# A change to a kernel

A Trainium2 kernel in raw Bass. Each change is traced through the code before it is run; then its result is given, and at the end why.

## The inputs

The reference program's inputs, by name, type and shape:

~~~text
L0_attn_x: float32 [8, 512, 128]
L0_attn_w_q: float32 [128, 1024]
L0_attn_w_kv: float32 [128, 2048]
L0_attn_w_out: float32 [1024, 128]
L0_attn_b_out: float32 [128]
L0_attn_sort_w: float32 [1, 12, 128, 64]
L0_ffn_attn_nw: float32 [128]
L0_ffn_attn_nb: float32 [128]
L0_ffn_wg: float32 [128, 8]
L0_ffn_inter_w: float32 [8, 128, 512]
L0_ffn_inter_b: float32 [8, 512]
L0_ffn_output_w: float32 [8, 512, 128]
L0_ffn_output_b: float32 [8, 128]
L0_ffn_res_inter_w: float32 [128, 512]
L0_ffn_res_inter_b: float32 [512]
L0_ffn_res_output_w: float32 [512, 128]
L0_ffn_res_output_b: float32 [128]
L0_ffn_res_coef: float32 [128, 2]
~~~

## The kernel

This version passes the check below. Parts that the changes do not touch are left out, as marked.

~~~python
from contextlib import ExitStack
import concourse.bass as bass
from concourse import mybir
F32 = mybir.dt.float32
BF16 = mybir.dt.bfloat16
I32 = mybir.dt.int32
ALU = mybir.AluOpType
ACT = mybir.ActivationFunctionType
AX_X = mybir.AxisListType.X
P = 128
TILES = 32
D = 128
# ... lines 13 to 17 left out
W = 8
SEQ = BUCKETS * W
TURNS = 4
TOK = 2 * SEQ
CHUNKS = 4
UNITS = 16
GROUPS = 8
# ... lines 25 to 27 left out
HALF = 32
# ... lines 29 to 36 left out
VEC = ROW_NB + 1
OUT_OF_SEQUENCE = -1.0e30
PART = TILES // TURNS
ROW = D + 4
BLOCK = PART * ROW
# ... lines 42 to 53 stand in the diff
    nc.vector.tensor_scalar(mean, a, 0.5, None, ALU.mult)
# ... lines 55 to 74 stand in the diff
              ("softmax", 9): ("ffn norm", "rows")}
def plan(chunks, following):
    def four(name, c):
        return [(name, c, n) for n in range(4)]
    steps = []
    for c in chunks:
        if c == CHUNKS - 1 and not following:
            out, u = ("out", c - 1), 4 * c
            steps += [("scores", u), out + (0,), ("softmax", u), ("scores", u + 1), out + (1,), ("to keys", u),
                      ("softmax", u + 1), ("scores", u + 2), ("values", u), ("to keys", u + 1),
                      ("softmax", u + 2), ("scores", u + 3), ("values", u + 1), ("to keys", u + 2),
                      ("softmax", u + 3), ("values", u + 2), ("to keys", u + 3), ("values", u + 3)]
            continue
        nxt = c + 1 if c + 1 < CHUNKS else 0
        if nxt:
            early = [four("v", nxt), four("k", nxt) + [("rt", nxt)], four("kn", nxt)[:2] + four("vr", nxt)[:2], four("kn", nxt)[2:] + four("vr", nxt)[2:]]
        else:
            early = [four("v", 0), [("feats", g) for g in range(3)] + [("logits", 0), ("logits", 1)], four("k", 0)[:2],
                     four("k", 0)[2:]]
        for k in range(4):
            u, jobs = 4 * c + k, early[k]
            steps.append(("scores", u))
            if k:
                h = len(jobs) // 2
                steps += jobs[:h] + [("to keys", u - 1)] + jobs[h:h + 1] + [("softmax", u)] + jobs[h + 1:]
                steps.append(("values", u - 1))
            elif c:
                steps += [("out", c - 1, 0), ("out", c - 1, 1), ("softmax", u)] + jobs
            else:
                steps += jobs[:2] + [("softmax", u)] + jobs[2:]
            if k == 1 and not nxt:
                steps.append(("R",))
        q = four("q", nxt)
        steps += q[:2] + [("to keys", u)] + q[2:]
# ... lines 109 to 122 stand in the diff
        self.base, self.it, self.per_turn = base, it, per_turn
        self.count = {"full": 0, "act": 0, "dve": 0}
        self.nth = {}
        for job in self.order:
            who = EMPTIED_BY[job[0]]
            self.nth[job] = (self.count["full"], self.count[who])
            self.count["full"] += 1
# ... lines 130 to 133 left out
    def total(self):
        return {k: self.base[k] + self.count[k] for k in self.base}
def attention_block(nc, ctx, x_sb, ident, vecs, w_gate, base_dram, A):
    def sb(name, cols, dt=F32):
        return ctx.enter_context(nc.sbuf_tensor(name, [P, cols], dt))
    def psum(name, cols):
        return ctx.enter_context(nc.psum_tensor(name, [P, cols], F32))
    def sem(name):
        return ctx.enter_context(nc.semaphore(name))
    w_qkv = sb("w_qkv", 3 * 1024)
# ... lines 144 to 150 stand in the diff
    r_t = sb("r_t", 4 * P)
    v_nat = sb("v_nat", W * 256)
    k_nat = sb("k_nat", W * 256)
    v_re = sb("v_re", W * 256)
    feats_t = v_re
    k_t = sb("k_t", 2 * TOK)
    keys_t = sb("keys_t", 2 * 16 * P)
    keys_loc = sb("keys_loc", 4 * PAD)
    q_diag = sb("q_diag", 4 * TOK)
    vals = [sb(f"vals{i}", 16 * 256) for i in range(2)]
    att_t = sb("att_t", 2 * TOK)
# ... lines 162 to 167 left out
    mask_loc = sb("mask_loc", WIDE)
    edge = sb("edge", GROUPS * 24)
    shifted = sb("shifted", GROUPS * 24)
    probs = sb("probs", GROUPS * 24)
    p_wide = sb("p_wide", GROUPS * P)
# ... lines 173 to 182 stand in the diff
    ps_o = psum("ps_o", 512)
    x_loaded = [sem(f"x_loaded{i}") for i in range(TURNS)]
    w_qkv_loaded = sem("w_qkv_loaded")
    sort_loaded = sem("sort_loaded")
    out_loaded = sem("out_loaded")
# ... lines 188 to 192 left out
    ffn_var = sem("ffn_var")
    ffn_root = sem("ffn_root")
    y_ready = sem("y_ready")
    base_ready = sem("base_ready")
    base_stored = sem("base_stored")
# ... lines 198 to 207 stand in the diff
    work_act = sem("work_act")
    work_dve = sem("work_dve")
    r_link = sem("r_link")
    r_exped = sem("r_exped")
    r_ready = sem("r_ready")
# ... lines 213 to 225 left out
    p_ready = sem("p_ready")
    p_spread = sem("p_spread")
    p_spread_dve = sem("p_spread_dve")
    e_full = sem("e_full")
    e_done = sem("e_done")
# ... lines 231 to 236 stand in the diff
    FIRST, TURN, LAST = first_plan(), plan(range(CHUNKS), True), plan(range(CHUNKS), False)
    before_first = {"full": 0, "act": 0, "dve": 0}
    before_turns = Banks(FIRST, before_first).total()
    per_turn = Banks(TURN, before_first).count
    def first_banks():
        return Banks(FIRST, before_first)
    def turn_banks(it):
        return Banks(TURN, before_turns, it, per_turn)
    def last_banks():
        return Banks(LAST, {k: before_turns[k] + (TURNS - 1) * per_turn[k] for k in per_turn})
    def spread(engine, u, g0, g1):
# ... lines 248 to 254 left out
        return engine.tensor_tensor(p_wide[:, g0 * n:g1 * n].rearrange("p (a m b) -> p a m b", m=shape[1], b=shape[2]),
                                    view(probs, 0, P, g0 * k, src), view(m[0], 0, P, 0, m[1]), ALU.mult)
    def full(eng, banks, job):
        eng.wait_ge(work_full, banks.value("full", banks.nth[job][0] + 1))
    def emptied(eng, banks, job):
        who = EMPTIED_BY[job[0]]
        eng.wait_ge(work_act if who == "act" else work_dve, banks.value(who, banks.nth[job][1] + 1))
    def bank(banks, job):
        o = banks.nth[job][0] % 2 * 512
        return work[:, o:o + 512]
    block = ctx.enter_context(nc.Block())
    @block.sync
    def _(sp):
        xd = A["x"].rearrange("b (t p) d -> p (b t) d", p=P)
        def load_x(i):
            sp.dma_start(xg[:, PART * i:PART * (i + 1), :], xd[:, PART * i:PART * (i + 1), :]).then_inc(x_loaded[i], 16)
# ... lines 271 to 278 left out
        sp.dma_start(bias_out[:, :], A["b_out"].rearrange("(a d) -> a d", a=1).to_broadcast([P, D])).then_inc(out_loaded, 16)
# ... lines 280 to 287 left out
        def local_values(banks):
            emptied(sp, banks, ("v", 0, 3))
            for b in range(2):
                for g in range(GROUPS):
# ... lines 292 to 294 left out
                    sp.dma_start(view(vals[0], lo * W, (hi - lo) * W, (b * GROUPS + g) * 256, [[1, 256]]),
                                 view(v_nat, src + lo, hi - lo, 0, [[256, W], [1, 256]])).then_inc(loc_loaded, 16)
        def turn(it, banks, following):
            for c in range(1, CHUNKS):
                emptied(sp, banks, ("v", c, 3))
                for g in range(16):
                    sp.dma_start(view(vals[c % 2], 0, 64, g * 256, [[1, 256]]),
                                 view(v_nat, 8 * g, 8, 0, [[256, W], [1, 256]])).then_inc(own_loaded, 16)
# ... lines 303 to 308 left out
                for g in range(16):
                    sp.dma_start(view(vals[c % 2], 64, 64, g * 256, [[1, 256]]),
                                 view(v_re, 8 * g, 8, 0, [[256, W], [1, 256]])).then_inc(mixed_loaded, 16)
            if following:
                local_values(banks)
        sp.wait_ge(consts_ready, 1)
        local_values(first_banks())
        with sp.Fori(0, TURNS - 1) as it:
            turn(it, turn_banks(it), True)
        turn(TURNS - 1, last_banks(), False)
        sp.wait_ge(base_stored, 32 * TURNS)
        sp.wait_ge(ffn_loaded, 96)
    @block.gpsimd
    def _(pool):
# ... lines 323 to 327 left out
        link(nc.gpsimd.memset(ident[:, :], 0.0))
        nc.gpsimd.affine_select(out=ident[:, :], in_=ident[:, :], compare_op=ALU.not_equal, fill=1.0,
                                base=0, pattern=[[-1, P]], channel_multiplier=1).then_inc(ident_ready, 1)
        nc.gpsimd.memset(x_sb[:, 0:BLOCK], 0.0)
        link(nc.gpsimd.memset(view(x_sb, 0, P, BLOCK + D, [[ROW, TILES], [1, ROW - D]]), 0.0))
        nc.gpsimd.iota(view(x_sb, 0, P, BLOCK + D, [[ROW, TILES]]).bitcast(I32), pattern=[[P, TILES]], base=0,
                       channel_multiplier=1)
        nc.gpsimd.memset(vals[0][:, :], 0.0)
# ... lines 336 to 341 left out
        for p0 in range(0, P, HALF):
            half = p0 // (2 * HALF)
            for m, buckets, a in ((mask_half, 1, 0), (mask_sort, 1, 4 * half),
                                         (mask_half_loc, 3, half), (mask_loc, 3, 4 * half)):
# ... lines 346 to 351 left out
            if half == 0:
                v = edge[p0:p0 + HALF, 0:W]
                link(nc.gpsimd.affine_select(out=v, in_=v, compare_op=ALU.is_ge, fill=OUT_OF_SEQUENCE,
                                             base=-W, pattern=[[0, W]], channel_multiplier=1))
            else:
                v = edge[p0:p0 + HALF, 7 * 24:7 * 24 + W]
# ... lines 358 to 373 stand in the diff
                    if h:
                        pool.wait_ge(base_stored, it * 32 + 16 * h)
                    nc.gpsimd.tensor_tensor(base_tmp[:, :].rearrange("p (t d) -> p t d", d=D), x_tiles(it, 4 * h, 4),
                                            y_tmp[:, h * 512:h * 512 + 512].rearrange("p (t d) -> p t d", d=D),
                                            ALU.add).then_inc(base_ready, 1)
                elif step[0] == "softmax":
# ... lines 380 to 384 left out
                        pool.wait_ge(base_stored, it * 32 + 32)
                    spread(nc.gpsimd, u, 0, POOL_GROUPS).then_inc(p_spread, 1)
        with pool.Fori(0, TURNS - 1) as it:
            turn(it, TURN, turn_banks(it))
# ... lines 389 to 414 stand in the diff
                    g = step[1]
                    empty(step, feats_t[:, g * 512:g * 512 + 512], bank(banks, step))
                elif kind == "R":
                    emptied(act, banks, ("logits", 1))
                    nc.scalar.activation(r_exp[:, :], r_exp[:, :], ACT.Exp).then_inc(r_exped, 1)
                elif kind == "v":
                    c, n = step[1:]
                    if n == 0:
                        if c == 1:
                            act.wait_ge(loc_loaded, it * 256 + 256)
                        elif steps is not FIRST:
                            act.wait_ge(own_loaded, it * 768 + 256 * ((c - 1) % CHUNKS))
                    empty(step, v_nat[:, n * 512:n * 512 + 512], bank(banks, step))
                elif kind == "k":
# ... lines 429 to 433 left out
                    empty(step, k_t[:, n * 512:n * 512 + 512] if c else keys_loc[:, o:o + SEQ], bank(banks, step))
                elif kind == "rt":
                    empty(step, r_t[:, :], bank(banks, step))
                elif kind == "q":
                    c, n = step[1:]
                    full(act, banks, step)
                    src = bank(banks, step)
                    for j in range(2):
                        ins = nc.scalar.copy(view(q_diag, 64 * j, 64, n * 1024 + j * HALF, [[64, 2 * GROUPS], [1, HALF]]),
                                             src[64 * j:64 * j + 64, :].rearrange("p (g q) -> p g q", q=HALF))
                    ins.then_inc(work_act, 1)
                elif kind == "kn":
                    c, n = step[1:]
                    empty(step, k_nat[:, n * 512:n * 512 + 512], bank(banks, step))
                elif kind == "vr":
# ... lines 449 to 451 left out
                    empty(step, view(v_re, 0, P, n * 64, [[256, W], [1, 64]]),
                          bank(banks, step).rearrange("p (t d) -> p t d", t=W))
                elif kind == "softmax":
# ... lines 455 to 459 left out
                elif kind == "to keys":
# ... lines 461 to 463 left out
                    nc.scalar.copy(p_t[u % 2][0:n, :], ps_e[0:n, :]).then_inc(e_done, 1)
                elif kind == "values":
                    u = step[1]
                    c, pp, b = u // 4, u // 2 % 2, u % 2
                    if u % 4 == 0 and c:
# ... lines 469 to 481 stand in the diff
    @block.vector
    def _(dve):
        done = [0]
        def link(ins):
# ... lines 486 to 504 stand in the diff
        def turn(it, steps, banks):
# ... lines 506 to 512 stand in the diff
            def sort_matrix():
                lw = [bank(banks, ("logits", g))[:, 0:(b - a) * 64].rearrange("p (h v) -> p h v", v=BUCKETS)
                      for g, (a, b) in enumerate(hs)]
                full(dve, banks, ("logits", 0))
                nc.vector.tensor_reduce(rmax[:, 0:8], lw[0], AX_X, ALU.max)
                full(dve, banks, ("logits", 1))
                rlink(0, nc.vector.tensor_reduce(rmax[:, 8:12], lw[1], AX_X, ALU.max))
                rlink(1, nc.vector.tensor_scalar(rmax, rmax, 0.0, None, ALU.max))
                for g, (a, b) in enumerate(hs):
                    nc.vector.scalar_tensor_tensor(
                        r_exp[:, a * 64:b * 64].rearrange("p (h v) -> p h v", v=BUCKETS), lw[g], 0.0,
                        view(rstat, 0, P, a, [[1, b - a], [0, BUCKETS]]), ALU.max, ALU.subtract).then_inc(work_dve, 1)
                dve.wait_ge(r_exped, it + 2)
                re3 = r_exp[:, :].rearrange("p (h v) -> p h v", v=BUCKETS)
                rlink(2, nc.vector.tensor_reduce(rsum, re3, AX_X, ALU.add))
                rlink(3, nc.vector.reciprocal(rinv, rsum))
                for b in range(2):
                    nc.vector.tensor_tensor(
                        view(r_blk, 64 * b, 64, 64 * b, [[P, SORT_HEADS], [1, 64]]),
                        view(r_exp, 64 * b, 64, 0, [[64, SORT_HEADS], [1, 64]]),
                        view(rstat, 64 * b, 64, 32, [[1, SORT_HEADS], [0, 64]]), ALU.mult).then_inc(r_ready, 1)
            def shifted_scores(u):
# ... lines 535 to 537 left out
                if u < 4:
                    wide = s_masked[:, :]
                    masked = wide.rearrange("p (g k) -> p g k", g=GROUPS)
                    scores = view(ps_s, 0, P, 0, [[P, GROUPS], [1, HALF_WIDE]])
                    mask = view(mask_half_loc, 0, P, 0, [[0, GROUPS], [1, HALF_WIDE]])
                    src, dst = wide.rearrange("p (g m k) -> p g k m", g=GROUPS, k=24), sv3
                else:
                    wide = s_masked[:, 0:GROUPS * 64]
                    masked = wide.rearrange("p (g s k) -> p g s k", g=GROUPS, s=2)
                    scores = view(ps_s, 0, P, 0, [[P, GROUPS], [HALF, 2], [1, HALF]])
                    mask = view(mask_half, 0, P, 0, [[0, GROUPS], [0, 2], [1, HALF]])
                    src, dst = wide.rearrange("p (a u t) -> p a t u", u=HALF // W, t=W), sv.rearrange("p (a t) -> p a t", t=W)
# ... lines 550 to 552 left out
                nc.vector.tensor_reduce(dst, src, AX_X, ALU.add).then_inc(picked, 1)
                dve.wait_ge(picked, it * UNITS + (u + 1))
                if u < 4:
                    nc.vector.tensor_tensor(sv, sv, edge[:, :], ALU.add).then_inc(edge_done, 1)
# ... lines 557 to 559 left out
                nc.vector.tensor_tensor(sv3, sv3, view(stat, 0, P, 0, [[1, GROUPS], [0, k]]),
                                        ALU.subtract).then_inc(shifted_ready, 1)
            def probabilities(u):
# ... lines 563 to 565 left out
                nc.vector.tensor_reduce(stat[:, GROUPS:2 * GROUPS], sv3, AX_X, ALU.add).then_inc(sum_done, 1)
# ... lines 567 to 571 left out
                nc.vector.tensor_tensor(probs[:, 0:GROUPS * k].rearrange("p (g k) -> p g k", k=k), sv3,
                                        view(stat, 0, P, 2 * GROUPS, [[1, GROUPS], [0, k]]), ALU.mult).then_inc(p_ready, 1)
# ... lines 574 to 578 left out
            def norm_link(ins):
                norm_links[0] += 1
                ins.then_inc(norm_chain, 1)
                dve.wait_ge(norm_chain, it * NORM_LINKS + norm_links[0])
            def ffn_norm(part):
                def x(t):
                    return x_sb[:, bass.ds(it * BLOCK + t * ROW, D)]
# ... lines 586 to 611 stand in the diff
                    probabilities(step[1])
                elif step[0] == "own keys":
                    emptied(dve, banks, ("k", step[1], 3))
                    nc.vector.tensor_copy(view(keys_t, 0, P, 0, [[P, 32], [1, 64]]),
                                          k_t[:, :].rearrange("p (g k) -> p g k", k=64)).then_inc(keys_copied, 1)
                elif step[0] == "kr":
                    c, n = step[1:]
                    pp, half = divmod(n, 2)
                    full(dve, banks, step)
# ... lines 621 to 645 stand in the diff
    @block.tensor
# ... lines 647 to 658 stand in the diff
                n = banks.nth[job][0]
                if n >= 2:
                    emptied(pe, banks, banks.order[n - 2])
                elif n == 0 and steps is not FIRST:
                    pe.wait_ge(work_act, banks.value("act", 0))
                    pe.wait_ge(work_dve, banks.value("dve", 0))
                return bank(banks, job)
            def scores(u):
                c, pp, b = u // 4, u // 2 % 2, u % 2
                if u == 0:
                    pe.wait_ge(work_act, banks.value("act", 0))
                elif u % 4 == 0:
                    emptied(pe, banks, ("q", c, 3))
                    emptied(pe, banks, ("kr", c, 3))
# ... lines 673 to 675 left out
                for g in range(GROUPS):
                    for half in range(2):
                        if c == 0:
                            n = HALF_WIDE
                            keys = view(keys_loc, 0, P, (pp * 2 + b) * PAD + g * 64 + half * 3 * W, [[1, n]])
                        else:
                            n = 64
                            keys = view(keys_t, 0, P, (pp * 16 + b * 8 + g) * P + half * HALF, [[64, 2], [1, HALF]])
                        o = (pp * 16 + b * 8 + g) * P + half * 64
                        last = nc.tensor.matmul(ps_s[64 * half:64 * half + 64, g * P:g * P + n], q_diag[:, o:o + 64], keys,
                                                start=True, stop=True)
                last.then_inc(s_full, 1)
            def to_keys(u):
# ... lines 689 to 693 left out
                for g in range(GROUPS):
                    last = nc.tensor.transpose(ps_e[0:n, g * P:g * P + P], p_wide[:, g * n:g * n + n], ident[:, :])
                last.then_inc(e_full, 1)
            def values(u):
# ... lines 698 to 707 left out
                for g in range(GROUPS):
                    for j in range(2):
                        o = (b * GROUPS + g) * 256 + (2 * pp + j) * 64
                        p = p_t[u % 2][0:n, g * P:(g + 1) * P].rearrange("k (h j q) -> k j h q", h=2, j=2)
                        last = nc.tensor.matmul(ps_o[64 * j:64 * j + 64, g * 64:g * 64 + 64], vals[c % 2][0:n, o:o + 64],
                                                p[:, j], start=True, stop=True)
                last.then_inc(o_full, 1)
            for step in steps:
                kind = step[0]
                if kind == "scores":
                    scores(step[1])
                elif kind == "to keys":
                    to_keys(step[1])
                elif kind == "values":
                    values(step[1])
                elif kind == "feats":
                    g = step[1]
                    if g == 0:
                        pe.wait_ge(xsum_ready, it + 2)
                    w = free_bank(step)
                    for h in range(4):
                        for part in range(2):
                            o = part * 1024 + (LOCAL_HEADS + 4 * g + h) * 64
# ... lines 731 to 736 stand in the diff
                        pe.wait_ge(sort_loaded, 16)
                    w = free_bank(step)
                    emptied(pe, banks, ("feats", 2))
                    for h in range((8, 4)[g]):
                        hh = 8 * g + h
                        last = nc.tensor.matmul(w[:, h * 64:h * 64 + 64], feats_t[:, hh * P:hh * P + P],
                                                sort_w[:, hh * 64:hh * 64 + 64], start=True, stop=True)
                    last.then_inc(work_full, 1)
# ... lines 745 to 751 stand in the diff
                                                w_qkv[:, 2048 + c * 256:2048 + c * 256 + 256], start=True, stop=True)
                    last.then_inc(work_full, 1)
                elif kind in ("q", "k"):
                    c, n = step[1:]
                    pp, b = divmod(n, 2)
                    o = (1024 if kind == "k" else 0) + (2 * c + pp) * P
                    nc.tensor.matmul(free_bank(step), w_qkv[:, o:o + P], xn_cur[:, b * SEQ:(b + 1) * SEQ],
                                     start=True, stop=True).then_inc(work_full, 1)
                elif kind == "rt":
# ... lines 761 to 763 left out
                    w = free_bank(step)
                    for h in range(4):
                        hh = 4 * (c - 1) + h
                        last = nc.tensor.transpose(w[:, h * P:h * P + P], r_blk[:, hh * P:hh * P + P], ident[:, :])
                    last.then_inc(work_full, 1)
                elif kind == "kn":
                    c, n = step[1:]
                    if n == 0:
                        emptied(pe, banks, ("k", c, 3))
                    w = free_bank(step)
                    for t in range(2):
                        for pp in range(2):
                            last = nc.tensor.transpose(w[:, t * 256 + pp * P:t * 256 + pp * P + P],
                                                       view(k_t, 0, P, pp * TOK + 2 * n + t, [[W, P]]), ident[:, :])
                    last.then_inc(work_full, 1)
                elif kind == "vr":
                    c, h = step[1:]
                    if h == 0:
                        emptied(pe, banks, ("rt", c))
                    nc.tensor.matmul(free_bank(step), r_t[:, h * P:h * P + P], view(v_nat, 0, P, h * 64, [[256, W], [1, 64]]),
                                     start=True, stop=True).then_inc(work_full, 1)
                elif kind == "kr":
                    c, n = step[1:]
                    pp, half = divmod(n, 2)
                    if n == 0:
                        emptied(pe, banks, ("kn", c, 3))
                    w = free_bank(step)
                    for t in range(4):
                        for j in range(2):
                            h = 2 * pp + j
                            o = (4 * half + t) * 256 + h * 64
                            last = nc.tensor.matmul(w[64 * j:64 * j + 64, t * P:t * P + P], k_nat[:, o:o + 64],
                                                    r_t[:, h * P:h * P + P], start=True, stop=True)
                    last.then_inc(work_full, 1)
                elif kind == "out":
# ... lines 799 to 801 left out
                    w = free_bank(step)
                    for t in range(4):
                        for pp in range(2):
                            o = pp * TOK + (4 * n + t) * P
                            last = nc.tensor.matmul(w[:, t * P:t * P + P], att_t[:, o:o + P],
                                                    w_out[:, (2 * c + pp) * D:(2 * c + pp) * D + D],
                                                    start=(pp == 0), stop=(pp == 1))
                    last.then_inc(work_full, 1)
        pe.wait_ge(ident_ready, 1)
        for n in range(2):
            transposed(n)
# ... lines 813 to 823 stand in the diff
        turn(TURNS - 1, LAST, last_banks())
def feed_forward_block(nc, ctx, x_sb, ident, vecs, w_gate, base_dram, A, out):
    def sb(name, cols, dt=F32):
        return ctx.enter_context(nc.sbuf_tensor(name, [P, cols], dt))
    def psum(name, cols):
        return ctx.enter_context(nc.psum_tensor(name, [P, cols], F32))
    def sem(name):
        return ctx.enter_context(nc.semaphore(name))
    E = EXPERTS
    CH = INTER // P
    SLOTS = E * CAP
    TOKENS = TILES * P
# ... lines 836 to 838 left out
    y = sb("y", PART * D)
    a_t = sb("a_t", TOKENS)
    blank = sb("blank", SLOTS // P * ROW)
# ... lines 842 to 848 left out
    before = sb("before", P, BF16)
# ... lines 850 to 852 left out
    spare = sb("spare", TILES)
    bn = sb("bn_b", 6 * PART)
    ln_small = sb("ln_small_b", 5 * PART)
    gates = sb("gates", TILES * (E + 2))
    work1 = sb("work1", TILES * E)
    work2 = sb("work2", TILES * E)
    chosen = sb("chosen", TILES * E)
    chosen_bf = sb("chosen_bf", TILES * E, BF16)
    s = {n: sb(n, TILES) for n in ("gmax", "cmax", "gsum", "csum", "top", "first", "slot", "kept", "lost", "share")}
    slot_i = sb("slot_i", TILES, I32)
# ... lines 863 to 865 left out
    xe_all = sb("xe_all", E * CAP // P * ROW)
# ... lines 867 to 869 left out
    disp = nc.dram_tensor("disp", (SLOTS + TOKENS, ROW), F32, kind="Internal").ap()
# ... lines 871 to 884 left out
    var_ready = sem("var_ready_b")
    root_ready = sem("root_ready_b")
    y_ready = sem("y_ready")
# ... lines 888 to 911 left out
    xt_done = sem("xt_done_b")
# ... lines 913 to 928 left out
    block = ctx.enter_context(nc.Block())
    @block.sync
    def _(sp):
# ... lines 932 to 939 left out
        sp.dma_start(moe[0:TOKENS, :].rearrange("(t p) d -> p t d", p=P),
                     view(blank, 0, P, 0, [[ROW, TILES], [1, D]])).then_inc(moe_blank, 16)
        sp.dma_start(acc[:, 0:(TURNS - 1) * TOK].rearrange("p (a d) -> p a d", d=TOK),
                     base_dram[1:TURNS].rearrange("a p d -> p a d")).then_inc(base_in, 16)
        def load_w1(e, i):
            sp.dma_start(w1[i][:, :], A["inter_w"][bass.ds(e, 1), :, :].rearrange("a p n -> (a p) n")).then_inc(w1_loaded[i], 16)
        def load_w2(e, i):
            sp.dma_start(w2[i][:, :].rearrange("p (c d) -> p c d", d=D),
                         A["output_w"][bass.ds(e, 1), :, :].rearrange("a (c p) d -> p (a c) d", p=P)).then_inc(w2_loaded[i], 16)
# ... lines 949 to 951 left out
        sp.wait_ge(scattered, 16 * TILES)
# ... lines 953 to 974 left out
    def _(pool):
# ... lines 976 to 1008 left out
    def gelu_steps(act, base, i, bias, chunks=range(CH)):
        for c in chunks:
            act.wait_ge(h_full, base + (c + 1))
            nc.scalar.activation(h_t[i][:, c * 512:c * 512 + 512], ps_h[:, (c % 2) * 512:(c % 2) * 512 + 512], GELU,
                                 bias=bias(c)).then_inc(h_done, 1)
    @block.scalar
    def _(act):
        act.sem_inc(h_done, BANKS)
        def columns(groups):
            for n in groups:
                act.wait_ge(t_full, n + 1)
                nc.scalar.activation(a_t[:, n * 512:n * 512 + 512], ps_t[:, (n % 2) * 512:(n % 2) * 512 + 512],
                                     ACT.Identity, scale=cols[:, c_nw:c_nw + 1],
                                     bias=cols[:, c_nb:c_nb + 1]).then_inc(t_done, 1)
        act.wait_ge(vecs_full, 1)
        nc.scalar.copy(cols[:, :], ps_l[:, 0:VEC]).then_inc(vecs_done, 1)
        act.wait_ge(vecs_done, 1)
        columns(range(0, 2))
        for n in range(2):
            act.wait_ge(var_ready, n + 1)
            nc.scalar.activation(ln_small[:, 2 * PART:3 * PART], ln_small[:, 4 * PART:5 * PART],
                                 ACT.Sqrt).then_inc(root_ready, 1)
# ... lines 1031 to 1043 left out
        with act.Fori(0, E // 2) as turn:
            for i in range(2):
                act.wait_ge(xt_full, turn * 2 + (i + 1))
                nc.scalar.activation(xe_t[i][:, :], ps_t[:, i * 512:i * 512 + 512], ACT.Identity,
                                     scale=cols[:, c_nw:c_nw + 1], bias=cols[:, c_nb:c_nb + 1]).then_inc(xt_done, 1)
# ... lines 1049 to 1051 left out
    def _(dve):
# ... lines 1053 to 1059 left out
        dve.wait_ge(root_ready, 1)
# ... lines 1061 to 1063 left out
        nc.vector.tensor_tensor(ag[:, TILES - PART:, :], x1g, yg, ALU.add).then_inc(base_ready, 1)
        dve.wait_ge(root_ready, 2)
        layer_norm_scale(nc, link, ln_small, PART)
        dve.wait_ge(base_ready, 1)
        layer_norm_rows(nc, ln_small, lambda t: x1g[:, t, :], lambda t: yg[:, t, :], PART).then_inc(rows_ready, 1)
# ... lines 1069 to 1107 left out
        def add_residual(turn, i):
            rv = res[i][:, :].rearrange("p (t d) -> p t d", d=D)
            dve.wait_ge(o_full, turn * 2 + (i + 1))
            nc.vector.tensor_tensor(rv, ps_o[:, i * 512:i * 512 + 512].rearrange("p (t d) -> p t d", d=D),
                                    view(res_b2, 0, P, 0, [[0, 4], [1, D]]), ALU.add).then_inc(o_done, 1)
# ... lines 1113 to 1117 left out
            nc.vector.tensor_tensor(xs, xs, res[i][:, :], ALU.add).then_inc(res_added, 1)
# ... lines 1119 to 1121 left out
        def finish_rows(turn, i):
# ... lines 1123 to 1125 left out
            nc.vector.tensor_tensor(ev, ps_o[:, i * 512:i * 512 + 512].rearrange("p (t d) -> p t d", d=D),
                                    be, ALU.add).then_inc(o_done, 1)
# ... lines 1128 to 1155 left out
        for i in range(4):
            dve.wait_ge(moe_in[i], 16)
            part = acc[:, i * 1024:(i + 1) * 1024]
            nc.vector.tensor_tensor(part, part, moe_sb[:, i * 1024:(i + 1) * 1024], ALU.add).then_inc(fin, 1)
    @block.tensor
    def _(pe):
        def columns(groups):
            for n in groups:
                if n >= 2:
                    pe.wait_ge(t_done, n - 1)
                for t in range(4):
                    T = 4 * n + t
                    last = nc.tensor.transpose(ps_t[:, (n % 2) * 512 + t * P:(n % 2) * 512 + t * P + P], rg[:, T, 0:D],
                                               ident[:, :])
                last.then_inc(t_full, 1)
        def gate_logits(groups):
            for n in groups:
                pe.wait_ge(t_done, n + 1)
                for T in range(4 * n, 4 * n + 4):
                    last = nc.tensor.matmul(ps_g[:, T * (E + 2):(T + 1) * (E + 2)], a_t[:, T * P:T * P + P],
                                            w_gate[:, :], start=True, stop=True)
            return last
        nc.tensor.transpose(ps_l[:, 0:VEC], vecs[0:VEC, :], ident[0:VEC, 0:VEC]).then_inc(vecs_full, 1)
# ... lines 1179 to 1184 left out
        def outer(base, passes, i, wb):
            pe.wait_ge(h_done, base + (BANKS + CH))
            pe.wait_ge(o_done, passes + 1)
            for j in range(4):
                for c in range(CH):
                    last = nc.tensor.matmul(ps_o[:, i * 512 + j * D:i * 512 + j * D + D],
                                            h_t[i][:, c * 512 + j * P:c * 512 + j * P + P],
                                            wb[:, c * D:c * D + D], start=(c == 0), stop=(c == CH - 1))
            last.then_inc(o_full, 1)
# ... lines 1194 to 1197 left out
        def expert_inner(turn, i):
            pe.wait_ge(w1_loaded[i], turn * 16 + 16)
            pe.wait_ge(xt_done, turn * 2 + (i + 1))
            inner(turn * (2 * CH) + (GRP * CH + CH * i), w1[i], xe_t[i][:, :])
        def expert_columns(turn, i):
            pe.wait_ge(xe_ready, turn * 2 + (i + 1))
            for j in range(4):
                last = nc.tensor.transpose(ps_t[:, i * 512 + j * P:i * 512 + j * P + P], xe[i][:, j * D:j * D + D],
                                           ident[:, :])
            last.then_inc(xt_full, 1)
# ... lines 1208 to 1211 left out
        for c in range(CH):
# ... lines 1213 to 1216 left out
            last = gate_logits(range(2 * c, 2 * c + 2))
        last.then_inc(g_full, 1)
# ... lines 1219 to 1223 left out
        for k in range(1, TILES):
            last = nc.tensor.matmul(ps_l[:, 64 + k * E:64 + TILES * E], ones[:, :], chosen_bf[:, 0:(TILES - k) * E],
                                    start=False, stop=(k == TILES - 1))
        last.then_inc(l_full, 1)
# ... lines 1228 to 1254 left out
def program(nc, A, out):
    with ExitStack() as outer:
        x_sb = outer.enter_context(nc.sbuf_tensor("x_sb", [P, (TURNS + 1) * BLOCK], F32))
        ident = outer.enter_context(nc.sbuf_tensor("ident", [P, P], F32))
# ... lines 1259 to 1281 left out
~~~

## The check

Each version is built for the chip and then run in the instruction-level simulator with its race detector on. The run must end, and the outputs must be finite and agree with the reference within bounds. A version can fail by a data race, a semaphore race, a deadlock, NaN or inf, wrong values, a read of memory that it has not written, or a refusal by the build. The simulator fills memory that was never written with NaN and refuses most reads of bytes that still belong to an earlier tile. The race detector takes semaphore waits and drains, with what follows from them, as order. Queue order serves between TensorE's matmuls and transposes, except in the row-tile case below; on another engine it does not order a compute instruction's write after an earlier compute instruction's read, whatever the distance. It also counts as data races, when nothing orders them, two engines on one PSUM bank and 32-partition quadrant, reads included; two matmuls from different row tiles of one tiling mode into one bank and quadrant; and two Pool instructions in which different Q7 cores both read or both write the same 16 partitions, the cores being counted from each operand's start partition. A wait on an engine's compute instruction covers its earlier compute instructions. Most reads of SBUF or PSUM bytes last written under another tensor's name are refused, padding included.

## Change 1, to the kernel above

~~~diff
--- before.py
+++ after.py
@@ -42,12 +42,12 @@
 def view(t, part, nparts, offset, dims):
     row = t.shape[1]
     return bass.AP(tensor=t, offset=part * row + offset, ap=[[row, nparts]] + dims)
-def layer_norm_stats(nc, link, x, stats, small, n, eps, var_ready):
+def layer_norm_stats(nc, link, x, stats, small, n, eps, var_ready, wide=PART, at=0):
     for t in range(n):
         last = nc.vector.bn_stats(stats[:, 6 * t:6 * t + 6], x(t))
     link(last)
     st = stats[:, 0:6 * n].rearrange("p (t s) -> p s t", s=6)
-    mean, _, a, b, v = (small[:, i * PART:i * PART + n] for i in range(5))
+    mean, _, a, b, v = (small[:, i * wide + at:i * wide + at + n] for i in range(5))
     nc.vector.tensor_tensor(a, st[:, 1, :], st[:, 4, :], ALU.add)
     nc.vector.tensor_tensor(b, st[:, 1, :], st[:, 4, :], ALU.subtract)
     link(nc.vector.tensor_tensor(v, st[:, 2, :], st[:, 5, :], ALU.add))
@@ -55,20 +55,22 @@
     nc.vector.tensor_scalar(v, v, 1.0 / D, eps, ALU.mult, ALU.add)
     link(nc.vector.tensor_tensor(b, b, b, ALU.mult))
     nc.vector.scalar_tensor_tensor(v, b, 0.25, v, ALU.mult, ALU.add).then_inc(var_ready, 1)
-def layer_norm_scale(nc, link, small, n):
-    _, rstd, a, b, v = (small[:, i * PART:i * PART + n] for i in range(5))
+def layer_norm_scale(nc, link, small, n, wide=PART):
+    _, rstd, a, b, v = (small[:, i * wide:i * wide + n] for i in range(5))
     link(nc.vector.reciprocal(rstd, a))
     link(nc.vector.tensor_tensor(b, rstd, rstd, ALU.mult))
     link(nc.vector.tensor_tensor(b, b, v, ALU.mult))
     link(nc.vector.tensor_scalar(b, b, -0.5, 1.5, ALU.mult, ALU.add))
     link(nc.vector.tensor_tensor(rstd, rstd, b, ALU.mult))
-def layer_norm_rows(nc, small, out, x, n):
+def layer_norm_rows(nc, small, out, x, n, wide=PART):
     for t in range(n):
-        last = nc.vector.tensor_scalar(out(t), x(t), small[:, t:t + 1], small[:, PART + t:PART + t + 1],
+        last = nc.vector.tensor_scalar(out(t), x(t), small[:, t:t + 1], small[:, wide + t:wide + t + 1],
                                        ALU.subtract, ALU.mult)
     return last
-EMPTIED_BY = {"feats": "act", "v": "act", "k": "act", "rt": "act", "q": "act", "kn": "act", "vr": "act",
+EMPTIED_BY = {"xt": "act", "feats": "act", "v": "act", "k": "act", "rt": "act", "q": "act", "kn": "act", "vr": "act",
               "logits": "dve", "kr": "dve", "out": "dve"}
+NEXT_AFTER = {("softmax", 0): ("next norm", "stats"), ("softmax", 5): ("next norm", 0), ("softmax", 7): ("next norm", 1),
+              ("values", 7): ("next bias",)}
 NORM_AFTER = {("softmax", 1): ("ffn norm", "x1"), ("values", 1): ("ffn root", 0), ("softmax", 4): ("ffn norm", "scale y"),
               ("values", 4): ("ffn norm", "y"), ("softmax", 5): ("ffn base", 0), ("softmax", 6): ("ffn base", 1),
               ("values", 5): ("ffn norm", "of y"), ("values", 6): ("ffn root", 1), ("softmax", 8): ("ffn norm", "scale rows"),
@@ -109,14 +111,15 @@
         if nxt:
             steps += [("own keys", nxt)] + four("kr", nxt)
         if nxt == 3 and following:
-            steps.append(("next x",))
+            steps += [("xt", 0), ("xt", 1), ("next x",)]
         steps.append(("values", u))
     steps += [("out", CHUNKS - 1, 0), ("out", CHUNKS - 1, 1)]
-    return [s for step in steps for s in (step, NORM_AFTER.get(step)) if s]
+    ahead = NEXT_AFTER if following else {}
+    return [s for step in steps for s in (step, ahead.get(step), NORM_AFTER.get(step)) if s]
 def first_plan():
     four = range(4)
-    return ([("v", 0, n) for n in four] + [("root", 1)] + [("feats", g) for g in range(3)] +
-            [("k", 0, n) for n in four] + [("root", 2), ("logits", 0), ("logits", 1), ("R",)] + [("q", 0, n) for n in four])
+    return ([("v", 0, n) for n in four] + [("feats", g) for g in range(3)] + [("k", 0, n) for n in four] +
+            [("logits", 0), ("logits", 1), ("R",)] + [("q", 0, n) for n in four])
 class Banks:
     def __init__(self, steps, base, it=None, per_turn=None):
         self.order = [s for s in steps if s[0] in EMPTIED_BY]
@@ -144,7 +147,7 @@
     w_out = sb("w_out", 8 * D)
     sort_w = sb("sort_w", SORT_HEADS * BUCKETS)
     bias_out = sb("bias_out", D)
-    xn_t = sb("xn_t", (TURNS - 1) * TOK)
+    xn_nat = sb("xn_nat", PART * D)
     xn_cur = sb("xn_cur", TOK)
     xsum_cur = sb("xsum_cur", P)
     r_blk = sb("r_blk", SORT_HEADS * P)
@@ -173,10 +176,9 @@
     stat = sb("stat", 3 * GROUPS)
     rstat = sb("rstat", 3 * 16)
     bn = sb("bn", 6 * PART)
-    ln_small = sb("ln_small", 5 * PART)
+    ln_small = sb("ln_small", 10 * PART)
     y_tmp = sb("y_tmp", PART * D)
     base_tmp = sb("base_tmp", PART // 2 * D)
-    xn_nat = vals[1]
     work = psum("work", 1024)
     ps_s = psum("ps_s", 1024)
     ps_e = psum("ps_e", 1024)
@@ -198,10 +200,10 @@
     var_ready = sem("var_ready")
     root_ready = sem("root_ready")
     xn_ready = sem("xn_ready")
+    next_var = sem("next_var")
     xt_full = sem("xt_full")
     xt_done = sem("xt_done")
     x_biased = sem("x_biased")
-    cur_ready = sem("cur_ready")
     xsum_ready = sem("xsum_ready")
     dve_chain = sem("dve_chain")
     work_full = sem("work_full")
@@ -231,6 +233,7 @@
     o_full = sem("o_full")
     o_done = sem("o_done")
     xg = x_sb[:, :].rearrange("p (t r) -> p t r", r=ROW)[:, PART:, 0:D]
+    WIDE_LN = 2 * PART
     def x_tiles(block, t, n):
         cols = x_sb[:, bass.ds(block * BLOCK + t * ROW, n * ROW)]
         return cols.rearrange("p (t r) -> p t r", r=ROW)[:, :, 0:D]
@@ -358,16 +361,17 @@
                 link(nc.gpsimd.affine_select(out=v, in_=v, compare_op=ALU.is_ge, fill=OUT_OF_SEQUENCE,
                                              base=HALF - W - 1, pattern=[[0, W]], channel_multiplier=-1))
         nc.gpsimd.memset(stat[:, :], 0.0).then_inc(consts_ready, 1)
+        def add_bias(block):
+            xv = x_tiles(block, 0, PART)
+            nc.gpsimd.tensor_tensor(xv, xv, view(bias_out, 0, P, 0, [[0, PART], [1, D]]), ALU.add).then_inc(x_biased, 1)
         pool.wait_ge(out_loaded, 32)
-        for i in range(TURNS):
-            pool.wait_ge(xn_ready, 2 * i + 2)
-            xv = xg[:, PART * i:PART * (i + 1), :]
-            nc.gpsimd.tensor_tensor(xv, xv, view(bias_out, 0, P, 0, [[0, PART], [1, D]]), ALU.add).then_inc(x_biased, 1)
+        pool.wait_ge(xn_ready, 2)
+        add_bias(1)
         def turn(it, steps, banks):
             for step in steps:
-                if step[0] == "next x":
-                    full(pool, banks, ("q", 3, 3))
-                    nc.gpsimd.tensor_copy(xn_cur[:, :], xn_t[:, bass.ds(it * TOK, TOK)]).then_inc(cur_ready, 1)
+                if step[0] == "next bias":
+                    pool.wait_ge(xn_ready, it * 2 + 4)
+                    add_bias(it + 2)
                 elif step[0] == "ffn base":
                     h = step[1]
                     pool.wait_ge(y_ready, it + 1)
@@ -389,26 +393,25 @@
         turn(TURNS - 1, LAST, last_banks())
     @block.scalar
     def _(act):
-        def root(i):
-            act.wait_ge(var_ready, i + 1)
-            nc.scalar.activation(ln_small[:, 2 * PART:3 * PART], ln_small[:, 4 * PART:5 * PART],
-                                 ACT.Sqrt).then_inc(root_ready, 1)
         def transposed(n):
             act.wait_ge(xt_full, n + 1)
-            dst = xn_cur[:, n * 512:n * 512 + 512] if n < 2 else xn_t[:, (n - 2) * 512:(n - 1) * 512]
-            nc.scalar.copy(dst, work[:, (n % 2) * 512:(n % 2) * 512 + 512]).then_inc(xt_done, 1)
+            nc.scalar.copy(xn_cur[:, n * 512:n * 512 + 512], work[:, n * 512:n * 512 + 512]).then_inc(xt_done, 1)
         def turn(it, steps, banks):
             def empty(job, dst, src):
                 full(act, banks, job)
                 nc.scalar.copy(dst, src).then_inc(work_act, 1)
             for step in steps:
                 kind = step[0]
-                if kind == "root":
-                    root(step[1])
-                elif kind == "ffn root":
+                if kind == "ffn root":
                     act.wait_ge(ffn_var, it * 2 + (step[1] + 1))
-                    nc.scalar.activation(ln_small[:, 2 * PART:3 * PART], ln_small[:, 4 * PART:5 * PART],
+                    n = PART if step[1] else WIDE_LN
+                    nc.scalar.activation(ln_small[:, 2 * WIDE_LN:2 * WIDE_LN + n], ln_small[:, 4 * WIDE_LN:4 * WIDE_LN + n],
                                          ACT.Sqrt).then_inc(ffn_root, 1)
+                elif kind == "xt":
+                    n = step[1]
+                    if n == 0:
+                        full(act, banks, ("q", 3, 3))
+                    empty(step, xn_cur[:, n * 512:n * 512 + 512], bank(banks, step))
                 elif kind == "feats":
                     if step[1] == 0 and steps is TURN:
                         act.wait_ge(mixed_loaded, it * 768 + 768)
@@ -469,13 +472,12 @@
                         full(act, banks, ("out", c - 1, 1))
                     act.wait_ge(o_full, it * UNITS + (u + 1))
                     nc.scalar.copy(att_t[:, pp * TOK + b * SEQ:pp * TOK + (b + 1) * SEQ], ps_o[:, :]).then_inc(o_done, 1)
-        root(0)
+        act.wait_ge(var_ready, 1)
+        nc.scalar.activation(ln_small[:, 2 * WIDE_LN:2 * WIDE_LN + PART], ln_small[:, 4 * WIDE_LN:4 * WIDE_LN + PART],
+                             ACT.Sqrt).then_inc(root_ready, 1)
         for n in range(2):
             transposed(n)
         turn(-1, FIRST, first_banks())
-        root(3)
-        for n in range(2, TILES // 4):
-            transposed(n)
         with act.Fori(0, TURNS - 1) as it:
             turn(it, TURN, turn_banks(it))
         turn(TURNS - 1, LAST, last_banks())
@@ -486,19 +488,16 @@
             done[0] += 1
             ins.then_inc(dve_chain, 1)
             dve.wait_ge(dve_chain, done[0])
-        def normalise(i, part=None):
-            if part != 1:
-                dve.wait_ge(x_loaded[i], 16)
-                layer_norm_stats(nc, link, lambda t: xg[:, PART * i + t, :], bn, ln_small, PART, 1e-5, var_ready)
-            if part == 0:
-                return
-            dve.wait_ge(root_ready, i + 1)
-            layer_norm_scale(nc, link, ln_small, PART)
+        def normalise_first():
+            dve.wait_ge(x_loaded[0], 16)
+            layer_norm_stats(nc, link, lambda t: xg[:, t, :], bn, ln_small, PART, 1e-5, var_ready, WIDE_LN)
+            dve.wait_ge(root_ready, 1)
+            layer_norm_scale(nc, link, ln_small, PART, WIDE_LN)
             for half in range(2):
-                t0 = PART * i + 4 * half
+                t0 = 4 * half
                 layer_norm_rows(nc, ln_small[:, 4 * half:], lambda t: xn_nat[:, (t0 + t) * D:(t0 + t + 1) * D],
-                                lambda t: xg[:, t0 + t, :], 4).then_inc(xn_ready, 1)
-            dve.wait_ge(xn_ready, 2 * i + 2)
+                                lambda t: xg[:, t0 + t, :], 4, WIDE_LN).then_inc(xn_ready, 1)
+            dve.wait_ge(xn_ready, 2)
         def bucket_sums():
             nc.vector.tensor_reduce(xsum_cur[:, :], xn_cur[:, :].rearrange("p (b w) -> p b w", w=W), AX_X,
                                     ALU.add).then_inc(xsum_ready, 1)
@@ -506,7 +505,7 @@
             rmax, rsum, rinv = (rstat[:, 16 * k:16 * k + SORT_HEADS] for k in range(3))
             hs = [(0, 8), (8, 12)]
             R_LINKS = 4
-            NORM_LINKS = 2 * (3 + 5) + 1
+            NORM_LINKS = 2 * (3 + 5) + 1 + 3
             def rlink(k, ins):
                 ins.then_inc(r_link, 1)
                 dve.wait_ge(r_link, it * R_LINKS + (R_LINKS + k + 1))
@@ -586,26 +585,37 @@
                 def y(t):
                     return y_tmp[:, t * D:t * D + D]
                 if part == "x1":
-                    layer_norm_stats(nc, norm_link, x, bn, ln_small, PART, 1e-5, ffn_var)
+                    layer_norm_stats(nc, norm_link, x, bn, ln_small, PART, 1e-5, ffn_var, WIDE_LN)
                 elif part == "scale y":
                     dve.wait_ge(ffn_root, it * 2 + 1)
-                    layer_norm_scale(nc, norm_link, ln_small, PART)
+                    layer_norm_scale(nc, norm_link, ln_small, WIDE_LN, WIDE_LN)
                 elif part == "y":
-                    layer_norm_rows(nc, ln_small, y, x, PART).then_inc(y_ready, 1)
+                    layer_norm_rows(nc, ln_small, y, x, PART, WIDE_LN).then_inc(y_ready, 1)
                 elif part == "of y":
                     dve.wait_ge(y_ready, it + 1)
-                    layer_norm_stats(nc, norm_link, y, bn, ln_small, PART, 1e-12, ffn_var)
+                    layer_norm_stats(nc, norm_link, y, bn, ln_small, PART, 1e-12, ffn_var, WIDE_LN)
                 elif part == "scale rows":
                     dve.wait_ge(ffn_root, it * 2 + 2)
-                    layer_norm_scale(nc, norm_link, ln_small, PART)
+                    layer_norm_scale(nc, norm_link, ln_small, PART, WIDE_LN)
                 else:
                     dve.wait_ge(base_ready, it * 2 + 2)
-                    norm_link(layer_norm_rows(nc, ln_small, x, y, PART))
+                    norm_link(layer_norm_rows(nc, ln_small, x, y, PART, WIDE_LN))
+            def next_norm(part):
+                def x(t):
+                    return x_sb[:, bass.ds((it + 2) * BLOCK + t * ROW, D)]
+                if part == "stats":
+                    layer_norm_stats(nc, norm_link, x, bn, ln_small, PART, 1e-5, next_var, WIDE_LN, PART)
+                    dve.wait_ge(next_var, it + 1)
+                else:
+                    layer_norm_rows(nc, ln_small[:, PART + 4 * part:], lambda t: xn_nat[:, (4 * part + t) * D:(4 * part + t + 1) * D],
+                                    lambda t: x(4 * part + t), 4, WIDE_LN).then_inc(xn_ready, 1)
             for step in steps:
                 if step[0] == "R":
                     sort_matrix()
                 elif step[0] == "ffn norm":
                     ffn_norm(step[1])
+                elif step[0] == "next norm":
+                    next_norm(step[1])
                 elif step[0] == "scores":
                     shifted_scores(step[1])
                 elif step[0] == "softmax":
@@ -621,25 +631,24 @@
                     nc.vector.tensor_copy(view(keys_t, 0, P, pp * 16 * P + 64 + half * 4, [[1, 4], [P, 16], [8, 8]]),
                                           bank(banks, step).rearrange("p (t g u) -> p t g u", t=4, g=16)).then_inc(work_dve, 1)
                 elif step[0] == "next x":
-                    dve.wait_ge(cur_ready, it + 1)
+                    emptied(dve, banks, ("xt", 1))
                     bucket_sums()
                 elif step[0] == "out":
                     n = step[2]
+                    if step[1] == n == 0:
+                        dve.wait_ge(x_biased, it + 1)
                     full(dve, banks, step)
                     xs = x_tiles(it + 1, 4 * n, 4)
                     nc.vector.tensor_tensor(xs, xs, bank(banks, step).rearrange("p (t d) -> p t d", d=D),
                                             ALU.add).then_inc(work_dve, 1)
-        normalise(0)
+        normalise_first()
         dve.wait_ge(xt_done, 2)
         bucket_sums()
-        normalise(1)
-        normalise(2, 0)
         dve.wait_ge(consts_ready, 1)
         turn(-1, FIRST, first_banks())
-        normalise(2, 1)
-        normalise(3)
         dve.wait_ge(consts_ready, 2)
-        dve.wait_ge(x_biased, TURNS)
+        for i in range(1, TURNS):
+            dve.wait_ge(x_loaded[i], 16)
         with dve.Fori(0, TURNS - 1) as it:
             turn(it, TURN, turn_banks(it))
         turn(TURNS - 1, LAST, last_banks())
@@ -647,12 +656,9 @@
     def _(pe):
         def transposed(n):
             pe.wait_ge(xn_ready, n + 1)
-            if n > 2:
-                pe.wait_ge(xt_done, n - 1)
             for t in range(4):
                 T = 4 * n + t
-                last = nc.tensor.transpose(work[:, (n % 2) * 512 + t * P:(n % 2) * 512 + t * P + P],
-                                           xn_nat[:, T * D:T * D + D], ident[:, :])
+                last = nc.tensor.transpose(work[:, T * P:T * P + P], xn_nat[:, T * D:T * D + D], ident[:, :])
             last.then_inc(xt_full, 1)
         def turn(it, steps, banks):
             def free_bank(job):
@@ -731,6 +737,14 @@
                             last = nc.tensor.matmul(w[64 * part:64 * part + 64, h * P:h * P + P],
                                                     w_qkv[:, o:o + 64], xsum_cur[:, :], start=True, stop=True)
                     last.then_inc(work_full, 1)
+                elif kind == "xt":
+                    n = step[1]
+                    pe.wait_ge(xn_ready, it * 2 + (n + 3))
+                    w = free_bank(step)
+                    for t in range(4):
+                        T = 4 * n + t
+                        last = nc.tensor.transpose(w[:, t * P:t * P + P], xn_nat[:, T * D:T * D + D], ident[:, :])
+                    last.then_inc(work_full, 1)
                 elif kind == "logits":
                     g = step[1]
                     if steps is FIRST:
@@ -745,7 +759,7 @@
                 elif kind == "v":
                     c, n = step[1:]
                     if c == 0 and n == 0 and steps is TURN:
-                        pe.wait_ge(cur_ready, it + 1)
+                        emptied(pe, banks, ("xt", 1))
                     w = free_bank(step)
                     for h in range(2):
                         last = nc.tensor.matmul(w[:, h * 256:h * 256 + 256], view(xn_cur, 0, P, 2 * n + h, [[W, P]]),
@@ -813,11 +827,6 @@
         pe.wait_ge(w_qkv_loaded, 32)
         pe.wait_ge(xt_done, 2)
         turn(-1, FIRST, first_banks())
-        totals = first_banks().total()
-        pe.wait_ge(work_act, totals["act"])
-        for n in range(2, TILES // 4):
-            transposed(n)
-        pe.wait_ge(xt_done, TILES // 4)
         pe.wait_ge(out_loaded, 32)
         with pe.Fori(0, TURNS - 1) as it:
             turn(it, TURN, turn_banks(it))
~~~

### Trace

1. The diff, hunk by hunk.
   - `layer_norm_*` gain `wide`, and `layer_norm_stats` also `at`.
   - `EMPTIED_BY` gains `"xt"`. `NEXT_AFTER` adds "next norm" and "next bias" steps. `plan` adds two xt jobs and uses `ahead`. `first_plan` loses its roots.
   - `xn_t` goes and `xn_nat` gets its own 1024 columns. `ln_small` grows to 80 columns.
   - `next_var` is added and `cur_ready` removed.
   - Pool: bias is added per block, and the xn_cur copy goes.
   - ScalarE: the first root is inlined, root 0 of a turn is 16 wide, and xt copies go into `xn_cur`.
   - VectorE: `normalise_first`, `NORM_LINKS` + 3, `next_norm`, and waits on `x_biased`, `x_loaded` and xt 1.
   - TensorE: xt transposes in the turn, and the late prologue transposes removed.

2. Layout of `ln_small`. The fields are 16 wide: mean 0-15, rstd 16-31, a 32-47, b 48-63, v 64-79. The current block takes the low 8 of each and the next block the high 8 (`at=8`). `layer_norm_rows(nc, ln_small[:, PART + 4 * part:], ...)` for part 1 reads mean at 12+t and rstd at 16+12+t = 28..31, inside the high half. The feed-forward block keeps the default `wide=PART` with its own tile. Fields and indices agree.

3. Are columns 8-15 of v written before the 16-wide Sqrt? In turn 0 "next norm stats" follows softmax 0 and waits `next_var` 1. "x1" follows softmax 1 and increments `ffn_var` to 1, and ScalarE then waits `it * 2 + 1` after values 1. That wait covers the earlier VectorE instructions. In LAST no next stats run, so the Sqrt reads the v left by it=2: finite, written and never used. No NaN arises.

4. Do later statistics destroy the next block's mean or rstd before use? DVE order is softmax 4 (scale y, 16 wide), softmax 5 (next norm 0), values 4 (y), values 5 (of y, n=8, at=0), softmax 7 (next norm 1), softmax 8 (scale rows, n=8). "of y", root 1 (`n = PART`) and scale rows touch only the low halves. The high halves survive. The mean write is unlinked itself, but the following `link(b*b)` covers it. `rstd` is covered by the fifth link of scale y.

5. Link count. Stats link 3 times and scale 5. A TURN has next stats 3, x1 3, scale 5, of y 3, scale 5 and rows 1, which is 20. `NORM_LINKS = 2 * (3 + 5) + 1 + 3` = 20. Turn 0 uses 1-20, turn 2 uses 41-60, and LAST starts at 60 with 17 links. No wait is out of step.

6. WAR on `bn` and on the high fields between turns. The reads of `bn` end at `link(v...)` before x1 restarts bn_stats. Next norm 1 of turn it reads mean and rstd high, and the links of scale rows at softmax 8 cover it before turn it+1 writes them. "of y" still waits `y_ready` before overwriting the low mean. All are ordered by semaphores.

7. `xn_ready`. The prologue gives 2, and turn it gives 2it+3 and 2it+4. The xt wait on TensorE is `it * 2 + (n + 3)`: turn 0 takes 3 and 4, turn 2 takes 7 and 8. The Pool wait is `it * 2 + 4`. All increments come in order from VectorE. Values agree.

8. WAR on `xn_nat`. TensorE reads it in the xt jobs near u=11. VectorE rewrites it in the next turn at softmax 5, after `emptied(dve, banks, ("xt", 1))`, which implies both transposes ended. For turn 0, `dve.wait_ge(xt_done, 2)` serves. Closed.

9. Can ScalarE overwrite `xn_cur` too early? The xt 0 copy waits `full(act, banks, ("q", 3, 3))`. In chunk 2 the v, k and q jobs of chunk 3 all precede the xt steps, so every TensorE reader is done. The last VectorE reader is `bucket_sums`; feats waited on `xsum_ready`, and ScalarE emptied feats before. New readers: v 0 waits for xt 1 emptied, and "next x" waits the same before `bucket_sums`. `xsum_cur` was last read by feats, earlier in the same chain.

10. Banks. The xt jobs follow kr in `order`, so `free_bank` waits for `order[n-2]`: kr 2 for xt 0, kr 3 for xt 1, both emptied by VectorE ahead of "next x". The following jobs wait for xt 0 and xt 1 in turn. `per_turn` counts them from the same list, and ScalarE meets them at the same place in `steps`, so `work_act` counts match. The outputs are 4 × 128 columns at fp32, one bank each. No collision.

11. The bias. `add_bias(1)` waits `xn_ready` 2, so the raw x of block 1 has been read. In turn it, Pool writes block it+2 after next norm 1 has read it. The `out` jobs write block it+1, and ("out", 0, 0) waits `x_biased` it+1: turn 0 needs 1, turn 1 needs 2, LAST needs 4 = 1+3. The first out of each turn is that one, at u=4. Values agree, and each block gets its bias once. Pool cores work on the same 128 partitions for reads and writes, so there is no cross-core overlap.

12. Is block it+2 loaded when read? VectorE waits `x_loaded[i]` for i 1..3 before the loop. it=2 reads block 4, the last of TURNS+1 = 5 blocks. Pool inherits this through `xn_ready`.

13. Waits lost with the removed TensorE block. The old chain through `xn_ready` 8 also carried VectorE's `consts_ready` 1. Now ("q", 0, 0) waits for logits 0 emptied by VectorE, which follows `consts_ready` 1. `scores(0)` waits `work_act` at the FIRST total, and the turn's first job waits both totals. Nothing printed loses its order. The hidden waits of the k and rt jobs are unchanged.

14. `vals[1]` no longer holds xn_nat. Chunks 1 and 3 fill partitions 0-63 and 64-127, 16 × 256 columns each, so it is written in full before `values`.

15. Cycle check. Pool at "next bias" needs VectorE's softmax 7 step, and Pool's own spread for u=7 came before. VectorE at out 0 needs the previous turn's bias. TensorE at xt needs softmax 7, long past by u=11. The "ffn base" step still waits `y_ready`, which VectorE reaches without Pool. No cycle.

16. Space: 12 KiB of xn_t goes, about 4.2 KiB comes. Every operand is fp32; Pool touches SBUF only. Legal.

17. Weighing: no fault was found. The riskiest new access is ScalarE's xt copy into `xn_cur`, closed by `full(act, banks, ("q", 3, 3))`. Next is the shared `ln_small`, closed by the disjoint halves. The forecast is a pass, with a small remainder for hidden lines.

Verdict before the run: it passes the check (chance of passing: 88 in 100).

### Result

The version passed the check. It also gave the right result on a Trainium2 chip.

## Why change 1 passed

A near version deadlocked:

~~~text
DeadlockException: Deadlock detected!
simulate(): machine quiescent with 44 timeline(s) still parked — deadlock:
  core 0 I-114: parked on SemWait { wait: SyncWait { sync_type: semaphore, id: 127, ant_name: Some("work_act"), wait_mode: sem_ge_reg, wait_value: None, wait_reg: Some("SP_tmp_111") }, receive_overhead_ns: 0 }
  core 0 I-1609: parked on SemWait { wait: SyncWait { sync_type: semaphore, id: 111, ant_name: Some("norm_chain"), wait_mode: sem_ge_reg, wait_value: None, wait_reg: Some("DVE_tmp_1606") }, receive_overhead_ns: 7 }
[cut]
~~~

From that version to this one:

~~~diff
--- before.py
+++ after.py
@@ -506,5 +506,5 @@
             hs = [(0, 8), (8, 12)]
             R_LINKS = 4
-            NORM_LINKS = 2 * (3 + 5) + 1 + 4
+            NORM_LINKS = 2 * (3 + 5) + 1 + 3
             def rlink(k, ins):
                 ins.then_inc(r_link, 1)
~~~

The easiest place to break is the `norm_chain` count. `norm_link` waits for `it * NORM_LINKS + norm_links[0]`, so `NORM_LINKS` must equal the increments that one looped turn really makes. This rule comes from the code.

The change adds `layer_norm_stats(..., next_var, ...)` to each looped turn, which links 3 times: after the last `bn_stats`, after the sum into `v`, and after `b * b`. Its last operation increments `next_var` instead. The old links are 3 + 5 + 3 + 5 + 1 = 17. The looped total is 20, and `2 * (3 + 5) + 1 + 3` is 20. LAST lacks the new links, but it starts at 60 and no turn follows it.

The near version had `+ 4`, so 21. Turn 0 multiplies by zero and passes, leaving 20. The first link of turn 1 raises the semaphore to 21 but waits for 22. Only VectorE's `norm_link` raises it, and VectorE is parked there. The message shows this kind of wait: I-1609 is parked on `norm_chain` with a register value, `DVE_tmp_1606`. The turn is not printed, but turn 1 follows from the count. I-114, parked on `work_act`, is likely SP waiting behind the stopped chain.

The trace in hindsight. The forecast was right. Step 5 decided it: 20 links against `NORM_LINKS` = 20, with turn ranges that recount correctly.

Step 3 is false where it says of the old `v` columns in LAST "never used". The 16-wide Sqrt reads them, and `scale y` with `n = WIDE_LN` reads `a` and `v` there again; only the resulting high `rstd` goes unread.

Step 15 is false where it says that VectorE reaches `y_ready` "without Pool". The "y" part follows values 4, and before it VectorE meets ("out", 0, 0), which waits for Pool's `x_biased` at `it + 1`. Its conclusion still holds for this wait, because that bias comes from the prologue or the previous turn, ahead of this turn's "ffn base" in Pool's order. The waits inside `probabilities` and the Pool softmax step are not fully printed; the passing run shows no deadlock there. Step 13 also leaned on hidden waits of the k and rt jobs, and the run found no race there.

To carry over. When a change adds linked operations to a looped turn whose waits use `it * CONSTANT + n`, recount the increments of one full turn and compare them with the constant. Check turn 1 by hand, because turn 0 multiplies the constant by zero and hides an error.
